# A change to a kernel

A Trainium2 kernel in raw Bass. Each change is traced through the code before it is run; then its result is given, and at the end why.

## The inputs

The reference program's inputs, by name, type and shape:

~~~text
x: float32 [3125, 256]
src: int32 [100000]
dst: int32 [100000]
edge_attr_64: float32 [100000, 64]
edge_weight: float32 [100000]
L0_gnn_w1: float32 [256, 256]
L0_gnn_gamma1: float32 [256]
L0_gnn_beta1: float32 [256]
L0_gnn_w2: float32 [256, 256]
L0_gnn_eps_weight: float32 [1]
L0_gnn_gamma_h: float32 [256]
L0_gnn_beta_h: float32 [256]
L0_mix_W_qkv: float32 [256, 384]
L0_mix_W_out: float32 [128, 256]
L0_mix_b_out: float32 [256]
L0_ffn_Wg: float32 [256, 8]
L0_ffn_bg: float32 [8]
L0_ffn_bias: float32 [8]
L0_ffn_W1: float32 [8, 256, 512]
L0_ffn_b1: float32 [8, 512]
L0_ffn_W2: float32 [8, 512, 256]
L0_ffn_b2: float32 [8, 256]
L1_gnn_Wq: float32 [256, 256]
L1_gnn_bq: float32 [256]
L1_gnn_Wk: float32 [256, 256]
L1_gnn_bk: float32 [256]
L1_gnn_Wv: float32 [256, 256]
L1_gnn_bv: float32 [256]
L1_gnn_We: float32 [64, 32]
L1_gnn_be: float32 [32]
L1_gnn_Wo: float32 [256, 256]
L1_gnn_bo: float32 [256]
L1_gnn_ln1_g: float32 [256]
L1_gnn_ln1_b: float32 [256]
L1_gnn_ln2_g: float32 [256]
L1_gnn_ln2_b: float32 [256]
L1_gnn_W1: float32 [256, 1024]
L1_gnn_b1: float32 [1024]
L1_gnn_W2: float32 [1024, 256]
L1_gnn_b2: float32 [256]
L1_gnn_alpha: float32 [1]
L1_gnn_beta: float32 [1]
L1_mix_Wq: float32 [256, 256]
L1_mix_bq: float32 [256]
L1_mix_Wk: float32 [256, 256]
L1_mix_bk: float32 [256]
L1_mix_Wv: float32 [256, 256]
L1_mix_bv: float32 [256]
L1_mix_Wo: float32 [256, 256]
L1_mix_bo: float32 [256]
L1_mix_W1: float32 [256, 1024]
L1_mix_b1: float32 [1024]
L1_mix_W2: float32 [1024, 256]
L1_mix_b2: float32 [256]
L1_mix_ln1_g: float32 [256]
L1_mix_ln1_b: float32 [256]
L1_mix_ln2_g: float32 [256]
L1_mix_ln2_b: float32 [256]
L1_ffn_Wr: float32 [256, 8]
L1_ffn_br: float32 [8]
L1_ffn_W1: float32 [8, 256, 512]
L1_ffn_b1: float32 [8, 512]
L1_ffn_W2: float32 [8, 512, 256]
L1_ffn_b2: float32 [8, 256]
L1_ffn_gamma: float32 [256]
L1_ffn_beta: float32 [256]
~~~

## The kernel

This version passes the check below. Parts that the changes do not touch are left out, as marked.

~~~python
from contextlib import ExitStack, contextmanager
import concourse.bass as bass
from concourse import mybir
F32 = mybir.dt.float32
I32 = mybir.dt.int32
U32 = mybir.dt.uint32
BF16 = mybir.dt.bfloat16
ACT = mybir.ActivationFunctionType
ALU = mybir.AluOpType
AX = mybir.AxisListType
N, D, E, ED = 3125, 256, 100000, 64
P = 128
NT = -(-N // P)
NP = NT * P
KB = D // P
SUBS = 4
EC = SUBS * P
NCH = -(-E // EC)
EP = NCH * EC
NI = NCH + NT - 1
# ... lines 21 to 23 left out
H, DH = 8, 32
# ... lines 25 to 29 left out
def hold(eng, sem, value, ticks):
    eng.wait_ge(sem, value)
    eng.sem_inc(ticks, 1)
# ... lines 33 to 42 left out
        def _(sp):
            sp.sem_clear(range(sh.first_semaphore, sh.first_semaphore + sh.semaphores))
    sh.semaphores = 0
def stage_edge_tables(nc, sh, dst, src, ew, ef_t):
    with ExitStack() as ctx:
        def sb(name, shape, dt=F32):
            return ctx.enter_context(nc.sbuf_tensor(name, shape, dt))
        def sem(name):
            return ctx.enter_context(semaphore(nc, sh, name))
# ... lines 52 to 63 left out
        through = sb("through", [P, NCH])
        before = sb("before", [P, NCH])
# ... lines 66 to 77 left out
        rows = sb("rows", [P, 3, 2, EC])
# ... lines 79 to 101 left out
        with nc.Block() as block:
            @block.sync
            def _(sp):
# ... lines 105 to 120 left out
                sp.dma_start(sh.tile_id[:, 0:NI], sh.tile_d.rearrange("(a i) -> a i", a=1)).then_inc(ids_in, 16)
                sp.dma_start(sh.chunk_id[:, 0:NI], sh.chunk_d.rearrange("(a i) -> a i", a=1)).then_inc(ids_in, 16)
# ... lines 123 to 157 left out
            def _(act):
                act.wait_ge(pads_set, 3)
                act.dma_start(sh.ef_p[:, E:EP], pad_f[:, :]).then_inc(ef_padded, 16)
                act.dma_start(sh.ef_p[:, 0:E], ef_t).then_inc(sh.ef_copied, 16)
                act.wait_ge(ef_padded, 16)
            @block.vector
            def _(dve):
# ... lines 165 to 220 left out
                dve.tensor_copy(goal[0:HI], rows[0:HI, 0]).then_inc(goal_ready, 1)
# ... lines 222 to 235 left out
def stage_norm(nc, sh, name, load=None, table=None, turn=True, source=None, to=None, gain=None, shift=None):
    with ExitStack() as ctx:
        def sb(n, shape, dt=F32):
            return ctx.enter_context(nc.sbuf_tensor(f"{name}_{n}", shape, dt))
        def sem(n):
            return ctx.enter_context(semaphore(nc, sh, f"{name}_{n}"))
# ... lines 242 to 256 left out
        act_ticks = sem("act_ticks")
        with nc.Block() as block:
# ... lines 259 to 275 left out
            def _(dve):
# ... lines 277 to 289 left out
                with dve.Fori(0, TG) as g:
                    for u in range(TU):
                        dve.tensor_scalar(to[:, bass.ds(TU * g + u, 1), :], source[:, bass.ds(TU * g + u, 1), :],
                                          mean_var[:, bass.ds(TU * g + u, 1), 0], rstd[:, bass.ds(TU * g + u, 1)],
                                          ALU.subtract, ALU.mult).then_inc(rows_ready, 1)
# ... lines 295 to 316 left out
            def _(pe):
                for t in range(NT if turn else 0):
                    pe.wait_ge(rows_ready, t + 1)
                    pe.wait_ge(turn_used, t + 1)
                    for k in range(KB):
                        last = pe.transpose(turned[:, t % TU, k * P:(k + 1) * P],
                                            to[:, t, k * P:(k + 1) * P], sh.ident[:, :])
                    last.then_inc(turn_ready, 1)
def stage_aggregate(nc, sh):
    UI = 4
    NB = UI * SUBS
    W = D + 1
    with ExitStack() as ctx:
        def sb(n, shape, dt=F32):
            return ctx.enter_context(nc.sbuf_tensor(f"agg_{n}", shape, dt))
        def sem(n):
            return ctx.enter_context(semaphore(nc, sh, f"agg_{n}"))
        index = sb("index", [P, NB], I32)
        rows = sb("rows", [P, NB, W])
        member = sb("member", [P, NB, P])
        sums = ctx.enter_context(nc.psum_tensor("agg_sums", [P, UI, 512], F32))
        ready = sem("ready")
        index_ready = sem("index_ready")
        gathered = [ctx.enter_context(nc.semaphore(f"agg_gathered{q}")) for q in range(NB)]
        weighted = sem("weighted")
        member_ready = sem("member_ready")
        summed = sem("summed")
        added = sem("added")
        pool_ticks = sem("pool_ticks")
        act_ticks = sem("act_ticks")
        with nc.Block() as block:
            @block.gpsimd
            def _(pool):
                with pool.Fori(0, NI // UI) as i:
                    for u in range(UI):
                        hold(pool, summed, UI * i + (u + 1), pool_ticks)
                        pool.tensor_copy(index[:, u * SUBS:(u + 1) * SUBS],
                                         sh.src_of[:, bass.ds((UI * i + u) * SUBS, SUBS)]).then_inc(index_ready, 1)
# ... lines 355 to 361 left out
            def _(act):
                with act.Fori(0, NI // UI) as i:
                    for u in range(UI):
                        for k in range(SUBS):
                            q = u * SUBS + k
                            hold(act, gathered[q], 16 * i + 16, act_ticks)
                            act.activation(rows[:, q, 0:D], rows[:, q, 0:D], ACT.Copy,
                                           scale=sh.weight_of[:, bass.ds((UI * i + u) * SUBS + k, 1)]
                                           ).then_inc(weighted, 1)
            @block.vector
            def _(dve):
# ... lines 373 to 375 left out
                dve.sem_inc(added, UI)
                with dve.Fori(0, NI // UI) as i:
                    for u in range(UI):
                        dve.wait_ge(summed, UI * i + (u + 1))
# ... lines 380 to 383 left out
                    for u in range(UI):
                        t = dve.value_load(sh.tile_id[0:1, bass.ds(UI * i + u, 1)], min_val=0, max_val=NT - 1)
                        dve.wait_ge(summed, UI * i + (u + 1 + UI))
                        dve.tensor_tensor(sh.acc[:, bass.ds(t, 1), 0:W].rearrange("p a w -> p (a w)"),
                                          sh.acc[:, bass.ds(t, 1), 0:W].rearrange("p a w -> p (a w)"),
                                          sums[:, u, 0:W], ALU.add).then_inc(added, 1)
                        dve.drain()
            @block.tensor
            def _(pe):
                pe.sem_inc(summed, UI)
                with pe.Fori(0, NI // UI) as i:
                    for u in range(UI):
                        pe.wait_ge(added, UI * i + (u + 1))
                        for k in range(SUBS):
                            q = u * SUBS + k
                            pe.wait_ge(weighted, NB * i + (q + 1))
                            pe.wait_ge(member_ready, NB * i + (q + 1))
                            last = pe.matmul(sums[:, u, 0:W], member[:, q, :], rows[:, q, :],
                                             start=(k == 0), stop=(k == SUBS - 1))
                        last.then_inc(summed, 1)
def stage_mix0(nc, sh, wk, wv, wq_t, w_out):
    HD = P
    with ExitStack() as ctx:
        def sb(n, shape, dt=F32):
            return ctx.enter_context(nc.sbuf_tensor(f"mix0_{n}", shape, dt))
        def ps(n, shape, dt=F32):
            return ctx.enter_context(nc.psum_tensor(f"mix0_{n}", shape, dt))
        def sem(n):
            return ctx.enter_context(semaphore(nc, sh, f"mix0_{n}"))
# ... lines 413 to 434 left out
        exp_ready = sem("exp_ready")
# ... lines 436 to 439 left out
        with nc.Block() as block:
            @block.sync
            def _(sp):
                sp.dma_start(wk_s[:, :, :], wk).then_inc(loaded, 16)
                sp.dma_start(wv_s[:, :, :], wv).then_inc(loaded, 16)
                sp.dma_start(wq_s[:, :], wq_t).then_inc(loaded, 16)
                sp.dma_start(wo_s[:, :], w_out).then_inc(loaded, 16)
            @block.tensor
            def _(pe):
# ... lines 449 to 456 left out
                pe.wait_ge(exp_ready, 2)
# ... lines 458 to 484 left out
            def _(act):
# ... lines 486 to 489 left out
                act.activation(kt[:, 0:N], kt[:, 0:N], ACT.Exp, bias=low[:, 0:1], accum_out=total[:, 0:1]
                               ).then_inc(exp_ready, 1)
# ... lines 492 to 497 left out
            def _(dve):
                dve.memset(kt[:, N:NP], 0.0).then_inc(exp_ready, 1)
# ... lines 500 to 503 left out
                dve.tensor_scalar(low[:, :], top[:, :], -1.0, None, ALU.mult).then_inc(top_ready, 1)
                dve.wait_ge(exp_ready, 2)
# ... lines 506 to 521 left out
def stage_gnn0(nc, sh, w1_t, w2_t, gamma1, beta1, gamma_h, beta_h, eps_w, b_out):
    NG = len(COLS)
    with ExitStack() as ctx:
        def sb(n, shape, dt=F32):
            return ctx.enter_context(nc.sbuf_tensor(f"gnn0_{n}", shape, dt))
        def ps(n, shape, dt=F32):
            return ctx.enter_context(nc.psum_tensor(f"gnn0_{n}", shape, dt))
        def sem(n):
            return ctx.enter_context(semaphore(nc, sh, f"gnn0_{n}"))
# ... lines 531 to 570 left out
        with nc.Block() as block:
            @block.sync
            def _(sp):
                sp.dma_start(w_s[:, 0], w1_t).then_inc(loaded, 16)
                sp.dma_start(w_s[:, 1], w2_t).then_inc(loaded, 16)
                for n, (g_, b_) in enumerate(((gamma1, beta1), (gamma_h, beta_h))):
                    sp.dma_start(gain[:, n, :], g_).then_inc(loaded, 16)
                    sp.dma_start(shift[:, n, :], b_).then_inc(loaded, 16)
                sp.dma_start(bias[:, :], b_out).then_inc(loaded, 16)
                sp.dma_start(eps_s[:, :], eps_w.partition_broadcast(P)).then_inc(loaded, 16)
            @block.gpsimd
            def _(pool):
                for g in range(TG):
                    t = slice(g * TU, (g + 1) * TU)
                    pool.tensor_tensor(sh.x[:, t, :], sh.x[:, t, :], sh.xn[:, t, :], ALU.add).then_inc(x_ready, 1)
# ... lines 586 to 668 left out
            def _(dve):
                dve.wait_ge(loaded, 128)
                dve.tensor_scalar(degree[:, :], sh.acc[:, :, D], 1.0, None, ALU.max).then_inc(degree_ready, 1)
                for g in range(TG):
                    t = slice(g * TU, (g + 1) * TU)
                    dve.scalar_tensor_tensor(out=sh.acc[:, t, 0:D], in0=sh.xn[:, t, :], scalar=eps_s[:, 0:1],
                                             in1=sh.acc[:, t, 0:D], op0=ALU.mult, op1=ALU.add).then_inc(y_ready, 1)
# ... lines 676 to 724 left out
def stage_gate(nc, sh, wg, bg, bias, b2):
    X8 = 8
    with ExitStack() as ctx:
        def sb(n, shape, dt=F32):
            return ctx.enter_context(nc.sbuf_tensor(f"gate_{n}", shape, dt))
        def sem(n):
            return ctx.enter_context(semaphore(nc, sh, f"gate_{n}"))
# ... lines 732 to 747 left out
        added = ctx.enter_context(nc.psum_tensor("gate_added", [P, 2, 512], F32))
# ... lines 749 to 757 left out
        with nc.Block() as block:
            @block.sync
            def _(sp):
                sp.dma_start(wg_s[:, :, :], wg).then_inc(loaded, 16)
                sp.dma_start(b_s[:, 0, :], bg.partition_broadcast(P)).then_inc(loaded, 16)
                sp.dma_start(b_s[:, 1, :], bias.partition_broadcast(P)).then_inc(loaded, 16)
                sp.dma_start(b2_s[:, :], b2).then_inc(loaded, 16)
# ... lines 765 to 787 left out
            def _(act):
                act.wait_ge(gap_ready, 1)
                act.activation(second[:, :], gap[:, :], ACT.Exp).then_inc(second_ready, 1)
                for t in range(NT):
                    act.wait_ge(turn_ready, t + 1)
                    if t >= 2:
                        act.wait_ge(bias_ready, t - 1)
                    act.activation(gate_t[:, t % 2, :], turned[0:X8, t % 2, 0:P], ACT.Copy).then_inc(turn_kept, 1)
# ... lines 796 to 833 left out
def stage_ffn(nc, sh, name, parts, w1_of, w2_of, b1_of, function, weight_of, into):
    with ExitStack() as ctx:
        def sb(n, shape, dt=F32):
            return ctx.enter_context(nc.sbuf_tensor(f"{name}_{n}", shape, dt))
        def sem(n):
            return ctx.enter_context(semaphore(nc, sh, f"{name}_{n}"))
# ... lines 840 to 850 left out
        summed = sem("summed")
        with nc.Block() as block:
            @block.sync
            def _(sp):
                with sp.Fori(0, parts // 2) as pair:
                    for q in range(2):
                        sp.wait_ge(down_ready, 2 * NGR * pair + NGR * (q + 1))
                        sp.dma_start(w1[:, q], w1_of(pair, q)).then_inc(weights_in[q], 16)
                        sp.dma_start(w2[:, q], w2_of(pair, q)).then_inc(weights_in[q], 16)
                        sp.dma_start(b1[:, q], b1_of(pair, q)).then_inc(weights_in[q], 16)
# ... lines 861 to 866 left out
            def _(pe):
                pe.sem_inc(down_ready, 2 * NGR)
                with pe.Fori(0, parts // 2) as pair:
                    for q in range(2):
                        hold(pe, weights_in[q], 48 * pair + 48, pe_ticks)
                        def body(n, g, tiles, q=q):
# ... lines 873 to 878 left out
                            pe.wait_ge(summed, n + 1)
# ... lines 880 to 887 left out
            def _(act):
                with act.Fori(0, parts // 2) as pair:
                    for q in range(2):
                        def body(n, g, tiles, q=q):
                            for m in range(FB):
                                act.wait_ge(up_ready, FB * n + (m + 1))
                                act.activation(hidden[:, m, 0:tiles * P], up[:, m, 0:tiles * P], function,
                                               bias=b1[:, q, m:m + 1]).then_inc(hidden_ready, 1)
                        groups(act, pair, q, body)
            @block.vector
            def _(dve):
                dve.sem_inc(summed, 1)
                with dve.Fori(0, parts // 2) as pair:
                    for q in range(2):
                        def body(n, g, tiles, q=q):
# ... lines 903 to 909 left out
                            last.then_inc(summed, 1)
                        groups(dve, pair, q, body)
def stage_rows(nc, sh, name, gain, shift, more=(), into=None, out=None):
    with ExitStack() as ctx:
        def sem(n):
            return ctx.enter_context(semaphore(nc, sh, f"{name}_{n}"))
        vectors = [gain, shift, *more]
        rows = ctx.enter_context(nc.sbuf_tensor(f"{name}_rows", [P, 2 + len(more), D], F32))
# ... lines 918 to 921 left out
        added = sem("added")
        stored = sem("stored")
        with nc.Block() as block:
            @block.sync
            def _(sp):
                for n, v in enumerate(vectors):
                    sp.dma_start(rows[:, n, :], v.partition_broadcast(P)).then_inc(loaded, 16)
                if out is not None:
                    for g in range(TG):
                        sp.wait_ge(added, g + 1)
# ... lines 932 to 940 left out
            def _(dve):
# ... lines 942 to 946 left out
                for g in range(TG):
                    t = slice(g * TU, (g + 1) * TU)
                    dve.tensor_tensor(sh.work[:, t, :], sh.work[:, t, :],
                                      rows[:, 0, :].unsqueeze(1).to_broadcast([P, TU, D]), ALU.mult).then_inc(scaled, 1)
                if into is not None:
                    for g in range(TG):
                        t = slice(g * TU, (g + 1) * TU)
                        dve.wait_ge(shifted, g + 1)
                        dve.tensor_tensor(into[:, t, :], into[:, t, :], sh.work[:, t, :], ALU.add).then_inc(added, 1)
            @block.gpsimd
            def _(pool):
                pool.wait_ge(shift_ready, 1)
                for g in range(TG):
                    t = slice(g * TU, (g + 1) * TU)
                    pool.wait_ge(scaled, g + 1)
                    pool.tensor_tensor(sh.work[:, t, :], sh.work[:, t, :],
                                       rows[:, 1, :].unsqueeze(1).to_broadcast([P, TU, D]), ALU.add).then_inc(shifted, 1)
def stage_mix1(nc, sh, wq, wk, wv, wo, bq, bk, bv, bo):
    NG = len(COLS)
    with ExitStack() as ctx:
        def sb(n, shape, dt=F32):
            return ctx.enter_context(nc.sbuf_tensor(f"mix1_{n}", shape, dt))
        def ps(n, shape, dt=F32):
            return ctx.enter_context(nc.psum_tensor(f"mix1_{n}", shape, dt))
        def sem(n):
            return ctx.enter_context(semaphore(nc, sh, f"mix1_{n}"))
# ... lines 973 to 995 left out
        exp_ready = sem("exp_ready")
# ... lines 997 to 1007 left out
        with nc.Block() as block:
            @block.sync
            def _(sp):
                for n, w in enumerate((wk, wq, wv, wo)):
                    sp.dma_start(w_s[:, n], w).then_inc(loaded, 16)
                for n, b in enumerate((bk, bq, bv)):
                    sp.dma_start(b_s[:, n, :], b).then_inc(loaded, 16)
                sp.dma_start(bo_s[:, :], bo.partition_broadcast(P)).then_inc(loaded, 16)
            @block.gpsimd
            def _(pool):
                pool.wait_ge(loaded, 128)
                for g in range(TG):
                    t = slice(g * TU, (g + 1) * TU)
                    pool.tensor_tensor(sh.work[:, t, :], sh.xn[:, t, :],
                                       bo_s[:, :].unsqueeze(1).to_broadcast([P, TU, D]), ALU.add).then_inc(biased, 1)
# ... lines 1023 to 1093 left out
            def _(act):
                act.wait_ge(loaded, 128)
                for q in range(2 * NG * KB):
# ... lines 1097 to 1103 left out
                    if q >= 1:
                        w = COLS[(q - 1) // KB % NG][1]
                        act.wait_ge(neg_ready, q)
                        act.activation(neg[:, (q - 1) % 2, 0:w], neg[:, (q - 1) % 2, 0:w], ACT.Exp).then_inc(exp_ready, 1)
                act.wait_ge(neg_ready, 2 * NG * KB)
                w = COLS[-1][1]
                act.activation(neg[:, 1, 0:w], neg[:, 1, 0:w], ACT.Exp).then_inc(exp_ready, 1)
# ... lines 1111 to 1116 left out
            def _(dve):
# ... lines 1118 to 1124 left out
                def finish(q):
                    n, g, m_ = q // (NG * KB), q // KB % NG, q % KB
                    c, w = COLS[g]
                    dve.wait_ge(exp_ready, q + 1)
# ... lines 1129 to 1165 left out
                for g, (c, w) in enumerate(COLS):
                    for m_ in range(KB):
# ... lines 1168 to 1174 left out
                        dve.tensor_tensor(phi[:, 1, m_, c:c + w], phi[:, 1, m_, c:c + w], rden[:, q % 2, 0:w],
                                          ALU.mult).then_inc(divided, 1)
# ... lines 1177 to 1182 left out
def stage_project(nc, sh, w, bq, bk, bv):
    with ExitStack() as ctx:
        def sem(n):
            return ctx.enter_context(semaphore(nc, sh, f"proj_{n}"))
# ... lines 1187 to 1208 left out
            def _(pe):
                pe.wait_ge(loaded, 64)
                for t in range(NT):
                    if t >= 2:
                        pe.wait_ge(kept, t - 1)
                    for a, z in ((0, 2 * D), (2 * D, 3 * D)):
                        for k in range(KB):
                            last = pe.matmul(out[:, t % 2, a // (2 * D), 0:z - a], sh.xt[:, k, t * P:(t + 1) * P],
                                             w_s[:, k, a:z], start=(k == 0), stop=(k == KB - 1))
                    last.then_inc(prod, 1)
            @block.vector
            def _(dve):
                dve.wait_ge(loaded, 64)
                for t in range(NT):
                    dve.wait_ge(prod, t + 1)
                    if t >= 4:
                        dve.wait_ge(stored[t % 4], 32 * (t // 4))
                    dve.tensor_tensor(sh.q[:, t, :], out[:, t % 2, 0, 0:D], b_s[:, 0:D], ALU.add)
                    dve.tensor_tensor(kv[:, t % 4, 0:D], out[:, t % 2, 0, D:2 * D], b_s[:, D:2 * D], ALU.add)
                    dve.tensor_tensor(kv[:, t % 4, D:2 * D], out[:, t % 2, 1, 0:D], b_s[:, 2 * D:3 * D], ALU.add
                                      ).then_inc(kept, 1)
def stage_scores(nc, sh, we, be):
    UI = 4
    NB = UI * SUBS
    with ExitStack() as ctx:
        def sb(n, shape, dt=F32):
            return ctx.enter_context(nc.sbuf_tensor(f"score_{n}", shape, dt))
        def ps(n, shape, dt=F32):
            return ctx.enter_context(nc.psum_tensor(f"score_{n}", shape, dt))
        def sem(n):
            return ctx.enter_context(semaphore(nc, sh, f"score_{n}"))
        index = sb("index", [P, NB], I32)
        rows = sb("rows", [P, NB, D])
        goal = sb("goal", [1, UI, EC], BF16)
        off = sb("off", [P, 2, EC])
        member = sb("member", [P, 2, EC])
        feats = sb("feats", [ED + 1, UI, EC])
        we_s = sb("we", [ED + 1, DH])
        summed = sb("summed", [P, 2, SUBS * D])
# ... lines 1248 to 1253 left out
        gathered = [ctx.enter_context(nc.semaphore(f"score_gathered{q}")) for q in range(NB)]
# ... lines 1255 to 1264 left out
        with nc.Block() as block:
            @block.gpsimd
            def _(pool):
                with pool.Fori(0, NI // UI) as i:
                    for u in range(UI):
                        hold(pool, rows_used, UI * i + (u + 1), pool_ticks)
                        pool.tensor_copy(index[:, u * SUBS:(u + 1) * SUBS],
                                         sh.src_of[:, bass.ds((UI * i + u) * SUBS, SUBS)]).then_inc(index_ready, 1)
                        hold(pool, index_ready, UI * i + (u + 1), pool_ticks)
                        for k in range(SUBS):
                            q = u * SUBS + k
                            pool.indirect_dma_start(rows[:, q, :], None, sh.k_d,
                                                    bass.IndirectOffsetOnAxis(ap=index[:, q:q + 1], axis=0)
                                                    ).then_inc(gathered[q], 16)
            @block.sync
            def _(sp):
                sp.dma_start(we_s[0:ED, :], we).then_inc(loaded, 16)
                sp.dma_start(we_s[ED:ED + 1, :], be).then_inc(loaded, 16)
                sp.wait_ge(sh.ef_copied, 16)
                with sp.Fori(0, NI // UI) as i:
                    for u in range(UI):
                        c = sp.value_load(sh.chunk_id[0:1, bass.ds(UI * i + u, 1)], min_val=0, max_val=NCH - 1)
                        sp.wait_ge(edge_ready, UI * i + (u + 1))
                        sp.dma_start(goal[:, u, :], sh.goal_d[bass.ds(UI * i + u, 1), :]).then_inc(goal_in[u], 16)
                        sp.dma_start(feats[0:ED, u, :], sh.ef_p[:, bass.ds(c * EC, EC)]).then_inc(feats_in[u], 16)
            @block.tensor
            def _(pe):
# ... lines 1292 to 1294 left out
                with pe.Fori(0, NI // UI) as i:
                    for pair in range(0, UI, 2):
# ... lines 1297 to 1301 left out
                        for u in (pair, pair + 1):
                            pe.wait_ge(feats_in[u], 16 * i + 16)
                            pe.wait_ge(rows_used, UI * i + (u + 1 + UI - 2))
                            for k in range(SUBS):
                                last = pe.matmul(edge[:, u % 2, k * DH:(k + 1) * DH], feats[:, u, k * P:(k + 1) * P],
                                                 we_s[:, :], start=True, stop=True)
                            last.then_inc(edge_ready, 1)
                        for u in (pair, pair + 1):
                            t = pe.value_load(sh.tile_id[0:1, bass.ds(UI * i + u, 1)], min_val=0, max_val=NT - 1)
                            pe.wait_ge(member_ready, UI * i + (u + 1))
                            pe.wait_ge(query_used, UI * i + (u + 1))
                            for k in range(SUBS):
                                last = pe.matmul(query[:, u % 2, k * D:(k + 1) * D], member[:, u % 2, k * P:(k + 1) * P],
                                                 sh.q[:, bass.ds(t, 1), :], start=True, stop=True)
                            last.then_inc(query_ready, 1)
            @block.scalar
            def _(act):
                act.sem_inc(off_ready, 2)
                with act.Fori(0, NI // UI) as i:
                    for pair in range(0, UI, 2):
# ... lines 1322 to 1325 left out
                        for u in (pair, pair + 1):
                            act.wait_ge(off_ready, UI * i + (u + 3))
                            act.wait_ge(query_ready, UI * i + (u + 1))
                            act.activation(member[:, u % 2, :], off[:, u % 2, :], ACT.Relu, bias=sh.ones[:, 0:1],
                                           scale=-1.0).then_inc(member_ready, 1)
            @block.vector
            def _(dve):
# ... lines 1333 to 1335 left out
                with dve.Fori(0, NI // UI) as i:
                    for pair in range(0, UI, 2):
                        for u in (pair, pair + 1):
# ... lines 1339 to 1341 left out
                            dve.tensor_tensor(
                                summed[:, u % 2, :].rearrange("p (k h d) -> p k h d", k=SUBS, h=H),
                                rows[:, u * SUBS:(u + 1) * SUBS, :].rearrange("p k (h d) -> p k h d", h=H),
                                edge[:, u % 2, 0:SUBS * DH].rearrange("p (k d) -> p k d", k=SUBS).unsqueeze(2)
                                .to_broadcast([P, SUBS, H, DH]), ALU.add).then_inc(rows_used, 1)
                        dve.drain()
                        for u in (pair, pair + 1):
                            dve.wait_ge(query_ready, UI * i + (u + 3))
                            dve.tensor_tensor(summed[:, u % 2, :], summed[:, u % 2, :], query[:, u % 2, :], ALU.mult
                                              ).then_inc(query_used, 1)
                        dve.drain()
                        for u in (pair, pair + 1):
                            dve.tensor_reduce(dots[:, u % 2, :], summed[:, u % 2, :].rearrange("p (g d) -> p g d", d=DH),
# ... lines 1355 to 1357 left out
                        dve.scalar_tensor_tensor(
                            out=sh.scores[:, bass.ds((UI * i + u) * SUBS * H, 2 * SUBS * H)]
                            .rearrange("p (k h) -> p k h", h=H),
                            in0=dots[:, :, :].rearrange("p n (k h) -> p (n k) h", h=H), scalar=float(DH) ** -0.5,
                            in1=sh.weight_of[:, bass.ds((UI * i + u) * SUBS, 2 * SUBS)].unsqueeze(2)
                            .to_broadcast([P, 2 * SUBS, H]), op0=ALU.mult, op1=ALU.mult)
                    dve.drain()
def stage_softmax(nc, sh):
# ... lines 1366 to 1368 left out
    NBL = NS // 16
    BIG = 1.0e30
    assert NS % 16 == 0 and PP <= P
    with ExitStack() as ctx:
        def sb(n, shape, dt=F32):
            return ctx.enter_context(nc.sbuf_tensor(f"max_{n}", shape, dt))
        def ps(n, shape, dt=F32):
            return ctx.enter_context(nc.psum_tensor(f"max_{n}", shape, dt))
        def sem(n):
            return ctx.enter_context(semaphore(nc, sh, f"max_{n}"))
        st = sb("st", [P, NBL, P])
        line = sb("line", [P, H, SL])
        free = sh.acc[:, :, :].rearrange("p t w -> p (t w)")
# ... lines 1382 to 1406 left out
        back_used = sem("back_used")
        keys_kept = sem("keys_kept")
        score_lines = sh.scores_d.rearrange("h (b s) e -> s h b e", s=16)
        def blocks(q):
            return range(4 * q, min(4 * q + 4, NBL))
        NQ = -(-NBL // 4)
        with nc.Block() as block:
            @block.tensor
            def _(pe):
                for q in range(NQ):
                    if q >= 4:
                        pe.wait_ge(turn_kept, q - 3)
                    for b in blocks(q):
                        last = pe.transpose(turned[:, q % 4, (b % 4) * P:(b % 4 + 1) * P],
                                            sh.scores[:, b * P:(b + 1) * P], sh.ident[:, :])
# ... lines 1422 to 1431 left out
                for q in range(NQ):
                    if q >= 4:
                        pe.wait_ge(back_used, q - 3)
                    for b in blocks(q):
# ... lines 1436 to 1438 left out
            def _(sp):
                sp.dma_start(key[0:PP, :], sh.key_d.rearrange("i e -> (i e)").rearrange("(p s) -> p s", s=SL)
                             ).then_inc(key_in, 16)
                sp.wait_ge(turn_kept, NQ)
                for s in range(16):
                    sp.dma_start(score_lines[s], st[s * H:(s + 1) * H, :, :]).then_inc(lines_out, 16)
                sp.wait_ge(lines_out, 256)
                sp.dma_start(line[0:PP, :, :], sh.scores_d.rearrange("h j e -> h (j e)")
                             .rearrange("h (p s) -> p h s", s=SL)).then_inc(lines_in, 16)
                for r in range(2):
                    sp.wait_ge(dve_small, 3 * r + 1)
                    sp.wait_ge(keys_kept, r + 1)
                    for n in range(2):
                        sp.dma_start(keys[:, n, 0:PP], side_t[H + n:H + n + 1, 0:PP]).then_inc(keys_moved, 16)
                sp.wait_ge(maxima, 1)
                sp.dma_start(sh.scores_d.rearrange("h j e -> h (j e)").rearrange("h (p s) -> p h s", s=SL),
                             line[0:PP, :, :]).then_inc(maxima_out, 16)
                sp.wait_ge(maxima_out, 16)
                for s in range(16):
                    sp.dma_start(st[s * H:(s + 1) * H, :, :], score_lines[s]).then_inc(maxima_in, 16)
            @block.scalar
            def _(act):
                for q in range(NQ):
                    n = len(blocks(q))
# ... lines 1463 to 1472 stand in the diff
                dve.memset(side_t[:, :], 0.0)
                dve.memset(same[:, :, :], 0.0)
                dve.memset(carry[:, :, :], 0.0)
                dve.wait_ge(key_in, 16)
                dve.memset(new[:, 0:1], 0.0)
                dve.memset(last_[:, SL - 1:SL], 0.0)
                dve.tensor_tensor(new[0:PP, 1:SL], key[0:PP, 1:SL], key[0:PP, 0:SL - 1], ALU.not_equal)
                dve.drain()
                dve.tensor_scalar(new[0:PP, 1:SL], new[0:PP, 1:SL], -BIG, None, ALU.mult)
                dve.drain()
                dve.tensor_copy(last_[0:PP, 0:SL - 1], new[0:PP, 1:SL])
                dve.wait_ge(lines_in, 16)
                for r in range(2):
                    near, far = (0, SL - 1) if r == 0 else (SL - 1, 0)
                    step = new if r == 0 else last_
                    for h in range(H):
                        if r == 0:
                            dve.tensor_tensor_scan(line[0:PP, h, :], step[0:PP, :], line[0:PP, h, :], -BIG,
                                                   ALU.add, ALU.max)
# ... lines 1492 to 1494 left out
                    dve.tensor_scalar(edge_key[0:PP, :], key[0:PP, :], key[0:PP, near:near + 1], -BIG,
                                      ALU.not_equal, ALU.mult)
# ... lines 1497 to 1516 left out
                    dve.tensor_scalar(same[:, 0:2, 0:PP], same[:, 0:2, 0:PP], -BIG, None, ALU.mult)
# ... lines 1518 to 1537 left out
                    dve.drain()
                    for h in range(H):
                        dve.scalar_tensor_tensor(out=line[0:PP, h, :], in0=edge_key[0:PP, :],
                                                 scalar=carried[0:PP, h:h + 1], in1=line[0:PP, h, :],
                                                 op0=ALU.add, op1=ALU.max)
                    dve.drain()
                dve.sem_inc(maxima, 1)
                for q in range(NQ):
                    a, z = 4 * q * P, 4 * q * P + len(blocks(q)) * P
                    dve.wait_ge(back_ready, q + 1)
                    dve.tensor_tensor(sh.scores[:, a:z], sh.scores[:, a:z], turned[:, q % 4, 0:z - a], ALU.subtract
                                      ).then_inc(back_used, 1)
def stage_attend(nc, sh):
    UI = 4
    NB = UI * SUBS
    W = D + H
    with ExitStack() as ctx:
        def sb(n, shape, dt=F32):
            return ctx.enter_context(nc.sbuf_tensor(f"att_{n}", shape, dt))
# ... lines 1557 to 1572 stand in the diff
                with pool.Fori(0, NI // UI) as i:
                    for u in range(UI):
                        hold(pool, summed, UI * i + (u + 1), pool_ticks)
                        pool.tensor_copy(index[:, u * SUBS:(u + 1) * SUBS],
                                         sh.src_of[:, bass.ds((UI * i + u) * SUBS, SUBS)]).then_inc(index_ready, 1)
# ... lines 1578 to 1592 stand in the diff
                            dve.tensor_scalar(member[:, u * SUBS + k, :], sh.lane[:, :],
                                              sh.lane_of[:, bass.ds((UI * i + u) * SUBS + k, 1)], None,
# ... lines 1595 to 1612 stand in the diff
                with pe.Fori(0, NI // UI) as i:
                    for u in range(UI):
# ... lines 1615 to 1625 stand in the diff
    with ExitStack() as ctx:
        def sb(n, shape, dt=F32):
            return ctx.enter_context(nc.sbuf_tensor(f"ao_{n}", shape, dt))
        def sem(n):
            return ctx.enter_context(semaphore(nc, sh, f"ao_{n}"))
        wo_s = sb("wo", [P, KB, D])
        bo_s = sb("bo", [P, D])
        b2_s = sb("b2", [P, D])
        ab = sb("ab", [P, 1])
        total = sb("total", [P, NT, H])
        at = sb("at", [P, 2, KB, P])
        out = sb("out", [P, 2, D])
        turned = ctx.enter_context(nc.psum_tensor("ao_turned", [P, 2, 512], F32))
        prod = ctx.enter_context(nc.psum_tensor("ao_prod", [P, 2, 512], F32))
        loaded = sem("loaded")
        divided = sem("divided")
        turn_ready = sem("turn_ready")
        turn_kept = sem("turn_kept")
        prod_ready = sem("prod_ready")
# ... lines 1645 to 1648 left out
        with nc.Block() as block:
            @block.sync
            def _(sp):
                sp.dma_start(wo_s[:, :, :], wo).then_inc(loaded, 16)
                sp.dma_start(bo_s[:, :], bo.partition_broadcast(P)).then_inc(loaded, 16)
                sp.dma_start(b2_s[:, :], b2.partition_broadcast(P)).then_inc(loaded, 16)
                sp.dma_start(ab[:, :], alpha.partition_broadcast(P)).then_inc(loaded, 16)
                sp.dma_start(sh.beta[:, :], beta.partition_broadcast(P)).then_inc(loaded, 16)
            @block.tensor
            def _(pe):
                pe.wait_ge(loaded, 80)
                def turn(t):
# ... lines 1661 to 1663 left out
                    for k in range(KB):
                        last = pe.transpose(turned[:, t % 2, k * P:(k + 1) * P], sh.acc[:, t, k * P:(k + 1) * P],
# ... lines 1666 to 1679 left out
            def _(act):
                for t in range(NT):
                    act.wait_ge(turn_ready, t + 1)
                    if t >= 2:
                        act.wait_ge(prod_ready, t - 1)
                    act.activation(at[:, t % 2, :, :].rearrange("p k n -> p (k n)"), turned[:, t % 2, 0:D], ACT.Copy
                                   ).then_inc(turn_kept, 1)
            @block.gpsimd
            def _(pool):
                pool.wait_ge(b2_ready, 1)
                for g in range(TG):
                    t = slice(g * TU, (g + 1) * TU)
                    pool.wait_ge(xn_ready, TU * (g + 1))
                    pool.tensor_tensor(sh.x[:, t, :], sh.x[:, t, :], sh.xn[:, t, :], ALU.add).then_inc(pooled, 1)
                    pool.wait_ge(pooled, 2 * g + 1)
                    pool.tensor_tensor(sh.x[:, t, :], sh.x[:, t, :],
                                       b2_s[:, :].unsqueeze(1).to_broadcast([P, TU, D]), ALU.add).then_inc(pooled, 1)
            @block.vector
            def _(dve):
                dve.wait_ge(loaded, 80)
                dve.tensor_scalar(b2_s[:, :], b2_s[:, :], sh.beta[:, 0:1], None, ALU.mult).then_inc(b2_ready, 1)
                dve.tensor_scalar(total[:, :, :], sh.acc[:, :, D:D + H], 0.5, None, ALU.max)
# ... lines 1702 to 1704 left out
                for g in range(TG):
                    for t in range(g * TU, (g + 1) * TU):
                        a = sh.acc[:, t, 0:D].rearrange("p (h d) -> p h d", h=H)
                        last = dve.tensor_tensor(a, a, total[:, t, :].unsqueeze(2).to_broadcast([P, H, DH]), ALU.mult)
                    last.then_inc(divided, 1)
                for t in range(NT):
# ... lines 1711 to 1713 left out
                    dve.scalar_tensor_tensor(out=sh.xn[:, t, :], in0=out[:, t % 2, :], scalar=ab[:, 0:1],
                                             in1=sh.xn[:, t, :], op0=ALU.mult, op1=ALU.add).then_inc(xn_ready, 1)
def stage_route(nc, sh, wr, br, b2):
    X8 = 8
    CAPACITY = float(-(-N * 5 // (4 * X8)))
    with ExitStack() as ctx:
        def sb(n, shape, dt=F32):
            return ctx.enter_context(nc.sbuf_tensor(f"route_{n}", shape, dt))
        def sem(n):
            return ctx.enter_context(semaphore(nc, sh, f"route_{n}"))
# ... lines 1724 to 1735 left out
        bank = ctx.enter_context(nc.psum_tensor("route_bank", [P, 2, 512], F32))
# ... lines 1737 to 1744 left out
        with nc.Block() as block:
            @block.sync
            def _(sp):
                sp.dma_start(wr_s[:, :, :], wr).then_inc(loaded, 16)
                sp.dma_start(br_s[:, :], br.partition_broadcast(P)).then_inc(loaded, 16)
                sp.dma_start(b2_s[:, :], b2).then_inc(loaded, 16)
            @block.tensor
            def _(pe):
                pe.wait_ge(loaded, 48)
                pe.wait_ge(mean_ready, 1)
                for k in range(KB):
                    last = pe.matmul(bank[:, 0, 0:X8], mean[:, k:k + 1].to_broadcast([P, P]), wr_s[:, k, :],
                                     start=(k == 0), stop=(k == KB - 1))
                last.then_inc(prod, 1)
                pe.wait_ge(column_ready, 1)
                pe.matmul(bank[:, 1, 0:D], column[:, 0:1].to_broadcast([X8, P]), b2_s[:, :], start=True, stop=True
                          ).then_inc(prod, 1)
            @block.scalar
            def _(act):
                for n, (a, b) in enumerate(((1, 1), (3, 4))):
                    act.wait_ge(act_in, n + 1)
                    act.activation(v[:, b, :], v[:, a, :], ACT.Exp).then_inc(act_out, 1)
                act.wait_ge(act_in, 3)
                act.activation(one[:, 4:5], one[:, 4:5], ACT.Exp).then_inc(act_out, 1)
            @block.gpsimd
            def _(pool):
                pool.wait_ge(row_ready, 1)
                for g in range(3):
                    t = slice(g * TU, (g + 1) * TU)
                    pool.tensor_tensor(sh.xn[:, t, :], sh.xn[:, t, :], row[:, :].unsqueeze(1).to_broadcast([P, TU, D]),
                                       ALU.add).then_inc(done, 1)
            @block.vector
            def _(dve):
                dve.tensor_reduce(mean[:, :], sh.xt[:, :, 0:N], AX.X, ALU.add)
                dve.drain()
                dve.tensor_scalar(mean[:, :], mean[:, :], 1.0 / N, None, ALU.mult).then_inc(mean_ready, 1)
# ... lines 1781 to 1783 left out
                def softmax(a, n, out):
# ... lines 1785 to 1792 left out
                    dve.tensor_scalar(v[:, out, :], v[:, out, :], one[:, 2:3], None, ALU.mult)
                    dve.drain()
                softmax(0, 0, 1)
                dve.tensor_scalar(v[:, 5, :], v[:, 1, :], float(N), 1e-30, ALU.mult, ALU.max)
# ... lines 1797 to 1799 left out
                dve.tensor_scalar(v[:, 7, :], v[:, 6, :], CAPACITY, 1.0, ALU.mult, ALU.min)
                dve.drain()
                dve.tensor_tensor(v[:, 2, :], v[:, 1, :], v[:, 7, :], ALU.mult)
# ... lines 1803 to 1816 left out
                dve.tensor_tensor(sh.share[:, 1:2], sh.share[:, 0:1], one[:, 4:5], ALU.mult)
                dve.drain()
                for j in range(2):
                    dve.tensor_scalar(v[:, 5 + j, :], sh.lane[:, 0:X8], place_f[:, j:j + 1], sh.share[:, j:j + 1],
                                      ALU.is_equal, ALU.mult)
# ... lines 1822 to 1824 left out
                dve.tensor_tensor(v[0:X8, 7, :], dense[0:X8, :], sh.ident[0:X8, 0:X8], ALU.mult)
# ... lines 1826 to 1830 left out
                for g in range(3, TG):
                    t = slice(g * TU, (g + 1) * TU)
                    dve.tensor_tensor(sh.xn[:, t, :], sh.xn[:, t, :], row[:, :].unsqueeze(1).to_broadcast([P, TU, D]),
                                      ALU.add)
def build(nc, a, out):
    with ExitStack() as ctx:
        def sb(name, shape, dt=F32):
            return ctx.enter_context(nc.sbuf_tensor(name, shape, dt))
        def dram(name, shape, dt=F32):
            return nc.dram_tensor(name, shape, dt, kind="Internal").ap()
        def blocks(w):
            return w.rearrange("(k p) f -> p k f", p=P)
        sh = Shared()
        sh.first_semaphore, sh.semaphores = 130, 0
        sh.dst_p = dram("dst_p", (EP,), I32)
        sh.src_p = dram("src_p", (EP,), I32)
        sh.ew_p = dram("ew_p", (EP,))
        sh.ef_p = dram("ef_p", (ED, EP))
        sh.tile_d = dram("tile_d", (NI,), I32)
        sh.chunk_d = dram("chunk_d", (NI,), I32)
        sh.key_d = dram("key_d", (NI, EC))
        sh.goal_d = dram("goal_d", (NI, EC), BF16)
        sh.xn_d = dram("xn_d", (NP, D))
        sh.k_d = dram("k_d", (NP, D))
        sh.v_d = dram("v_d", (NP, D))
        sh.scores_d = dram("scores_d", (H, NS, P))
        sh.ident = sb("ident", [P, P])
        sh.lane = sb("lane", [P, P])
        sh.ones = sb("ones", [P, P])
        sh.ones_b = sb("ones_b", [1, P], BF16)
        sh.minus_row = sb("minus_row", [P, 1])
        sh.tile_id = sb("tile_id", [1, NI], I32)
        sh.chunk_id = sb("chunk_id", [1, NI], I32)
        sh.src_of = sb("src_of", [P, NS], I32)
        sh.lane_of = sb("lane_of", [P, NS])
        sh.weight_of = sb("weight_of", [P, NS])
        sh.x = sb("x", [P, NT, D])
        sh.xn = sb("xn", [P, NT, D])
        sh.xt = sb("xt", [P, KB, NP])
        sh.acc = sb("acc", [P, NT, D + H])
        sh.work = sh.acc[:, :, 0:D]
        sh.beta = sb("beta", [P, 1])
        sh.expert = sb("expert", [P, 2], I32)
        sh.share = sb("share", [P, 2])
        sh.ef_copied = ctx.enter_context(nc.semaphore("ef_copied"))
# ... lines 1876 to 1878 left out
        with nc.sbuf_tensor("c0", [P, KB, D], F32) as sh.c0:
# ... lines 1880 to 1885 left out
        with nc.sbuf_tensor("gate", [P, NT, 8], F32) as sh.gate:
# ... lines 1887 to 1908 left out
        with nc.sbuf_tensor("scores", [P, NS * H], F32) as sh.scores:
# ... lines 1910 to 1971 left out
~~~

## The check

Each version is built for the chip and then run in the instruction-level simulator with its race detector on. The run must end, and the outputs must be finite and agree with the reference within bounds. A version can fail by a data race, a semaphore race, a deadlock, NaN or inf, wrong values, a read of memory that it has not written, or a refusal by the build. The simulator fills memory that was never written with NaN and refuses most reads of bytes that still belong to an earlier tile.

## Change 1, to the kernel above

~~~diff
--- before.py
+++ after.py
@@ -1463,10 +1463,6 @@
                     act.wait_ge(turn_ready, q + 1)
                     act.activation(st[:, 4 * q:4 * q + n, :].rearrange("p b e -> p (b e)"), turned[:, q % 4, 0:n * P],
                                    ACT.Copy).then_inc(turn_kept, 1)
-                for q in range(NQ):
-                    a, z = 4 * q * P, 4 * q * P + len(blocks(q)) * P
-                    act.wait_ge(back_used, q + 1)
-                    act.activation(sh.scores[:, a:z], sh.scores[:, a:z], ACT.Exp)
             @block.vector
             def _(dve):
                 dve.memset(keys[:, :, :], -2.0)
@@ -1557,16 +1553,17 @@
         def sem(n):
             return ctx.enter_context(semaphore(nc, sh, f"att_{n}"))
         index = sb("index", [P, NB], I32)
-        rows = sb("rows", [P, NB, D])
+        rows = sb("rows", [P, NB, W])
         member = sb("member", [P, NB, P])
         sums = ctx.enter_context(nc.psum_tensor("att_sums", [P, UI, 512], F32))
-        totals = ctx.enter_context(nc.psum_tensor("att_totals", [P, UI, 512], F32))
         index_ready = sem("index_ready")
         gathered = [ctx.enter_context(nc.semaphore(f"att_gathered{q}")) for q in range(NB)]
+        exp_ready = sem("exp_ready")
         ready = sem("ready")
         summed = sem("summed")
         added = sem("added")
         pool_ticks = sem("pool_ticks")
+        act_ticks = sem("act_ticks")
         with nc.Block() as block:
             @block.gpsimd
             def _(pool):
@@ -1578,15 +1575,29 @@
                         hold(pool, index_ready, UI * i + (u + 1), pool_ticks)
                         for k in range(SUBS):
                             q = u * SUBS + k
-                            pool.indirect_dma_start(rows[:, q, :], None, sh.v_d,
+                            pool.indirect_dma_start(rows[:, q, 0:D], None, sh.v_d,
                                                     bass.IndirectOffsetOnAxis(ap=index[:, q:q + 1], axis=0)
                                                     ).then_inc(gathered[q], 16)
+            @block.scalar
+            def _(act):
+                with act.Fori(0, NI // UI) as i:
+                    for u in range(UI):
+                        hold(act, summed, UI * i + (u + 1), act_ticks)
+                        act.activation(rows[:, u * SUBS:(u + 1) * SUBS, D:W],
+                                       sh.scores[:, bass.ds((UI * i + u) * SUBS * H, SUBS * H)]
+                                       .rearrange("p (k h) -> p k h", h=H), ACT.Exp).then_inc(exp_ready, 1)
             @block.vector
             def _(dve):
                 dve.memset(sh.acc[:, :, :], 0.0)
                 dve.drain()
                 dve.sem_inc(added, UI)
                 with dve.Fori(0, NI // UI) as i:
+                    tile = [dve.value_load(sh.tile_id[0:1, bass.ds(UI * i + u, 1)], min_val=0, max_val=NT - 1)
+                            for u in range(UI)]
+                    def add(u):
+                        dve.wait_ge(summed, UI * i + (u + 1 + UI))
+                        a = sh.acc[:, bass.ds(tile[u], 1), :].rearrange("p a w -> p (a w)")
+                        dve.tensor_tensor(a, a, sums[:, u, 0:W], ALU.add).then_inc(added, 1)
                     for u in range(UI):
                         dve.wait_ge(summed, UI * i + (u + 1))
                         for k in range(SUBS):
@@ -1595,18 +1606,18 @@
                                               ALU.is_equal)
                         for k in range(SUBS):
                             dve.wait_ge(gathered[u * SUBS + k], 16 * i + 16)
-                        r = rows[:, u * SUBS:(u + 1) * SUBS, :].rearrange("p k (h d) -> p (k h) d", h=H)
-                        dve.tensor_tensor(r, r, sh.scores[:, bass.ds((UI * i + u) * SUBS * H, SUBS * H)].unsqueeze(2)
-                                          .to_broadcast([P, SUBS * H, DH]), ALU.mult)
+                        dve.wait_ge(exp_ready, UI * i + (u + 1))
+                        r = rows[:, u * SUBS:(u + 1) * SUBS, 0:D].rearrange("p k (h d) -> p k h d", h=H)
+                        e = rows[:, u * SUBS:(u + 1) * SUBS, D:W]
+                        dve.tensor_tensor(r, r, e.unsqueeze(3).to_broadcast([P, SUBS, H, DH]), ALU.mult)
                         dve.drain().then_inc(ready, 1)
-                    for u in range(UI):
-                        t = dve.value_load(sh.tile_id[0:1, bass.ds(UI * i + u, 1)], min_val=0, max_val=NT - 1)
-                        dve.wait_ge(summed, UI * i + (u + 1 + UI))
-                        a = sh.acc[:, bass.ds(t, 1), 0:D].rearrange("p a w -> p (a w)")
-                        dve.tensor_tensor(a, a, sums[:, u, 0:D], ALU.add)
-                        a = sh.acc[:, bass.ds(t, 1), D:W].rearrange("p a w -> p (a w)")
-                        dve.tensor_tensor(a, a, totals[:, u, 0:H], ALU.add).then_inc(added, 1)
-                        dve.drain()
+                        if u >= 2:
+                            add(u - 2)
+                    dve.drain()
+                    add(UI - 2)
+                    dve.drain()
+                    add(UI - 1)
+                    dve.drain()
             @block.tensor
             def _(pe):
                 pe.sem_inc(summed, UI)
@@ -1615,11 +1626,7 @@
                         pe.wait_ge(added, UI * i + (u + 1))
                         pe.wait_ge(ready, UI * i + (u + 1))
                         for k in range(SUBS):
-                            q = u * SUBS + k
-                            pe.matmul(sums[:, u, 0:D], member[:, q, :], rows[:, q, :],
-                                      start=(k == 0), stop=(k == SUBS - 1))
-                            last = pe.matmul(totals[:, u, 0:H], member[:, q, :],
-                                             sh.scores[:, bass.ds(((UI * i + u) * SUBS + k) * H, H)],
+                            last = pe.matmul(sums[:, u, 0:W], member[:, u * SUBS + k, :], rows[:, u * SUBS + k, :],
                                              start=(k == 0), stop=(k == SUBS - 1))
                         last.then_inc(summed, 1)
 def stage_attention_out(nc, sh, wo, bo, alpha, beta, b2):
~~~

### Trace

1. The diff, in order.
   - Softmax, ACT: the loop that waits on `back_used` and runs Exp in place over `sh.scores` goes away.
   - Attend, allocations: `rows` widens from D=256 to W=264. PSUM `totals` goes. Semaphores `exp_ready` and `act_ticks` arrive.
   - Attend, Pool: the gather lands in `rows[:, q, 0:D]`.
   - Attend, ACT: a new program writes Exp of a scores slice into `rows[..., D:W]`.
   - Attend, DVE: four `value_load`s at the loop head; `add(u)` takes one sum of W columns; the multiplier is `e` from `rows`; adds run two units late.
   - Attend, PE: one matmul of W columns replaces two.

2. Counts. NCH = ceil(100000/512) = 196, NT = 25, NI = 220, so NI // UI = 55 trips with no remainder. The new Exp on trip i, unit u covers score columns (4i+u)*32 to +32. Trip 0 unit 0 covers 0:32, trip 27 unit 2 covers 3520:3552, trip 54 unit 3 covers 7008:7040. The printed block walk in softmax ends at 7040 = 880*8. All scores are covered once and none lies out of bounds.

3. Does the removal in softmax lose an ordering? The deleted wait was ACT on `back_used` q+1. The remaining user is PE, `pe.wait_ge(back_used, q - 3)`, and DVE still increments it on each subtract, so no wait starves. DVE writes the final `sh.scores` inside the softmax block; the new reader is ACT in the next stage's `nc.Block()`. DVE reads of these scores crossed the same boundary before, from ACT. The boundary separates stages for `sh.acc`, `sh.xn` and the rest as well. The raw subtracted scores are now what the next stage gets, and its Exp supplies exactly the removed function once.

4. Who writes `rows[:, q, D:W]` before the first read? ACT writes `rows[:, u*4:(u+1)*4, D:W]`, shape [128,4,8], from a [128,4,8] view of 32 score columns. Entry (k,h) takes score (4(4i+u)+k)*8+h, which matches the old PE slice `((UI*i+u)*SUBS+k)*H`. DVE waits `exp_ready` at 4i+u+1: values 1 to 4 on trip 0, 109 to 112 on trip 27, 217 to 220 on trip 54. ACT is the sole incrementer, once per unit, in order. No column is left unwritten.

5. Does PE read the exp columns without an order? PE waits `ready` 4i+u+1, which comes from `dve.drain().then_inc(ready, 1)`. DVE passed the `exp_ready` wait before that drain, so ACT's completed write precedes DVE's wait, its drain and PE's read. The Pool gather is in the same chain through `gathered[u*SUBS+k]` at 16i+16.

6. Reuse of `rows` slots. ACT holds on `summed` 4i+u+1. PE gives 4 at the start, so trip 0 needs 1 to 4 and passes. On trip 1 unit 0 it needs 5, the completion of trip 0 unit 0's last matmul. That matmul followed `ready` 1, after DVE read `e` and wrote `r`. Thus both DVE and PE are done with the slot. Pool holds the same value before its gather. The gather writes columns 0:256 and ACT columns 256:264, disjoint bytes, so their mutual order does not matter.

7. Can the late adds deadlock? On trip 0, DVE prepares units 0, 1, 2 (`ready` 3), then `add(0)` waits `summed` 5. PE needs `added` 1 (given 4) and `ready` 1, so it reaches 5. Unit 3 gives `ready` 4, then `add(1)` waits 6; `add(2)` waits 7 and `add(3)` waits 8. From PE, ACT and Pool for all four units need only `summed` 1 to 4, already held. On trip 1, unit 0 needs `summed` 5, and PE needs `added` 5, which is 4 + `add(0)`. On trip 54, `add(3)` waits 224 = 4 + 220, the final PE count. Every wait has an earlier supplier.

8. Adjacent adds may hit the same node tile: is the read-modify-write of `acc` ordered? The Trainium skill, on the Vector engine, says the automatic pipe flush does not make a same-engine read-after-write safe, so explicit separations are needed. `add(0)` comes after unit 2's drain. Before `add(1)` stands unit 3's `dve.drain().then_inc(ready, 1)`. Before `add(2)` stands the drain after the loop, before `add(3)` another, and after it the last, which separates it from the next trip's `add(0)`. Every pair is separated. The tensor_scalars of unit 3 after `add(0)` write `member` only, and the multiply touches `rows` only. Both are disjoint from `acc`.

9. PSUM. Unit u owns `sums[:, u]`, 2048 bytes, one bank; 264 fp32 is 1056 bytes. `add(u)` reads bank u only after `summed` reports that unit's last matmul. PE rewrites bank u on the next trip after `added` 4(i+1)+u+1, which is that add's increment. While DVE runs `add(0)`, PE may write banks 1 or 2: different banks. Each bank has one group, `start` at k=0. The Trainium skill's PSUM page makes the first matmul of a group clear the bank's bits, so having one 264-column group also keeps a single group per bank.

10. Operands. The multiply uses [P,4,8,32] with strides (264,32,1) and (264,1,0): partition plus three free dimensions. The scores stage's add has the same form, with broadcast `edge` strides (32,0,1), so the count of dimensions is accepted; the zero step merely moves to the last dimension, where `total...unsqueeze(2)` in attention-out has it. `e` and `r` do not overlap within one instruction. ACT uses fp32 SBUF operands. The acc view, 264 contiguous elements, matches `sums[:, u, 0:W]`. The four values from `value_load` are taken inside the trip in which they are used. Whether each holds its own register is decided by lines not printed; four live values are few.

11. Space and names. `rows` grows 512 bytes per partition, to 16896. With `member` (8192) and `index` (64), attend takes 25152 bytes, while softmax under the same `scores` holds `st` alone at 28160. Attend cannot be the peak. PSUM shrinks. Two more semaphores give attend 7 counted ones, against 8 in aggregate.

12. Values. Columns 0:D receive sum(member*v*exp), columns D:W sum(member*exp), landing in `acc[..., D:W]` as the later reciprocal expects. Padding rows get the same Exp as before, so no new infinity source appears.

13. Weighing: no fault was found. The riskiest new access is the deferred `acc` accumulation across `add(0)` and `add(1)` on a shared tile, closed by unit 3's `dve.drain().then_inc(ready, 1)`. Next is PE's read of ACT's exp columns, closed by DVE's `exp_ready` wait ahead of `ready`. The forecast is a pass, with a small remainder for the unprinted register handling.

Verdict before the run: it passes the check (chance of passing: 92 in 100).

### Result

The version passed the check.

## Why change 1 passed

A near version failed with a data race:

~~~text
RaceCondition: Single-core race (core 0)
READ(acc) without proper synchronization with prior op WRITE(acc) which is DVE instruction #3179, but this READ is only synchronized with DVE instructions through #3178.
Prior Instruction I-8140 : DVE TensorTensor out=[dt.float32@acc_set:R[DVE_tmp_8145][[6600, 128], [1, 264]]] in=[dt.float32@acc_set:R[DVE_tmp_8145][[6600, 128], [1, 264]], dt.float32@att_sums_set+512:[[2048, 128], [1, 264]]] op=AluOpType.add  update:S[att_added]++1
[cut]
~~~

From that version to this one:

~~~diff
--- before.py
+++ after.py
@@ -1614,4 +1614,5 @@
                         if u >= 2:
                             add(u - 2)
+                    dve.drain()
                     add(UI - 2)
                     dve.drain()
~~~

The delicate place is the running sum in `sh.acc`. Each `add(u)` reads and writes the 264 columns of one node tile, and `tile[u]` is known only at run time, so consecutive adds can hit the same tile. Each must therefore be separated from the previous one on DVE.

In the new loop `add(0)` runs after unit 2's drain. Unit 3's `dve.drain().then_inc(ready, 1)` stands between `add(0)` and `add(1)`. `add(1)` is the last statement of the loop body, and `add(UI - 2)` follows it. Only the `dve.drain()` after the loop parts those two, and two more drains cover `add(UI - 1)` and the next trip.

The near version lacks exactly that line. Its message names a prior `acc` write reading `att_sums_set+512`, which is bank 1, so the write is `add(1)`. The later reader is cut off and is likely `add(2)`. The waits on `summed` order PE before DVE and do not make DVE's own earlier write visible.

The deciding rule is in the Trainium skill's VectorE page and in the message: the automatic flush after an instruction does not make a same-engine read-after-write safe. That two adjacent adds also go wrong on the chip was not run.

The exp columns are closed separately by `dve.wait_ge(exp_ready, UI * i + (u + 1))` before `ready`.

The trace in hindsight. The forecast was right. Step 8 decided it: it names the drain after the loop as the one before `add(2)`, the line the near version lacks. The recount agrees: 220 units in 55 trips, last score slice 7008:7040, final `summed` 224, 25152 bytes for attend, 7 and 8 counted semaphores. Step 10 left the registers of the four `value_load`s open; the pass settles that for the build and simulator. Step 12's later reciprocal rests on left-out lines, and step 3 leans on the boundary between `nc.Block()` stages, whose code is not printed; the pass shows no race across it there.

To carry over. When read-modify-write adds at a runtime index are deferred into a software pipeline, list every consecutive pair on the engine, including the last of the loop body against the first of the tail and the tail against the next trip, and find the drain or wait between them.
